# Edge-conditioned graph network: four message passes with layer norms

A Trainium2 kernel in raw Bass, and a series of changes to it. Each change is traced through the code, then its result is given.

The kernel makes four passes over 100352 padded edges in 98 groups of eight 128-edge tiles: a first pass that applies SiLU to the messages, then three passes whose edge weights go through a ReLU. For each group gpsimd gathers node rows into one of the two buffers of `xg`, the tensor engine turns edge features into per-edge weights in `w_ps`, and the vector engine multiplies, reduces and spreads the messages. The scalar engine builds most of the one-hot rows, and matmuls then scatter the messages into `acc`. The sync engine loads the edge features, which vector and scalar split into three bf16 parts, and stores the parts to DRAM for the passes to read. Every engine runs its own stream, and counted semaphores such as `prep`, `gathered`, `prod_done` and `scat_done` order reads and writes between them.

## The inputs

The reference program's inputs, by name, type and shape:

~~~text
x: float32 [3125, 16]
src: int32 [100000]
dst: int32 [100000]
edge_attr_16: float32 [100000, 16]
edge_attr_8: float32 [100000, 8]
node_vec1: float32 [3125, 1]
L0_gnn_W_msg_tp: float32 [16, 8, 16]
L0_gnn_W_msg_lin: float32 [16, 16]
L0_gnn_W_upd_tp: float32 [16, 16, 16]
L0_gnn_W_upd_lin: float32 [16, 16]
L1_gnn_Wn1: float32 [16, 256]
L1_gnn_bn1: float32 [256]
L1_gnn_Wr1: float32 [16, 16]
L1_gnn_b1: float32 [16]
L1_gnn_Wn2: float32 [16, 256]
L1_gnn_bn2: float32 [256]
L1_gnn_Wr2: float32 [16, 16]
L1_gnn_b2: float32 [16]
L1_gnn_Wn3: float32 [16, 256]
L1_gnn_bn3: float32 [256]
L1_gnn_Wr3: float32 [16, 16]
L1_gnn_b3: float32 [16]
~~~

## The kernel

This version passes the check below.

~~~python
import concourse.bass as bass
from concourse import mybir
from contextlib import ExitStack
N_NODES, F = 3125, 16
N_EDGES, F_EDGE0 = 100000, 8
FF = F * F
LAYERS = 3
P = 128
LO = P // F
HI = 392
NODES = LO * HI
QUARTER = HI // 4
G = 8
TILES = 784
EDGES = TILES * P
GROUPS = TILES // G
ROUNDS = GROUPS // 2
HALF = G // 2
PAD_NODE = NODES - 1
ROWS0, ROWS = 6 * F_EDGE0, 6 * F
KROWS = 112
CH0 = 1568
CHUNKS0 = EDGES * F_EDGE0 // P // CH0
CH1 = EDGES * F // P // ROUNDS
EPS = 1e-5
NORM_MSG = float(1.0 / (F * F_EDGE0) ** 0.5)
NORM_UPD = float(1.0 / (F * F) ** 0.5)
NORM_LIN = float(1.0 / F ** 0.5)
ACT_TILES = ((1, 3, 4, 5, 6, 7), (2, 4, 5, 6, 7))
def upto(g, n, k):
    return (g + 2) * n + k
def gnn_kernel(nc, x_rows, x_t, src_i, dst_i, ea0, ea1, w0_rep, w_rep, w_sel0, w_sel, bd_msg, bd_upd,
               bd_root, bias_root, bd_tp, ident_d, iota_d, avg_d, out):
    f32, bf16, i32 = mybir.dt.float32, mybir.dt.bfloat16, mybir.dt.int32
    ALU, ACT, AX = mybir.AluOpType, mybir.ActivationFunctionType, mybir.AxisListType
    table = nc.dram_tensor("node_table", [NODES, F], f32, kind="Internal").ap()
    parts0 = nc.dram_tensor("edge_parts0", [ROWS0, EDGES], bf16, kind="Internal").ap()
    parts1 = nc.dram_tensor("edge_parts1", [ROWS, EDGES], bf16, kind="Internal").ap()
    ctx = ExitStack()
    with ctx:
        def sb(name, shape, dt=f32):
            return ctx.enter_context(nc.sbuf_tensor(name, shape, dt))
        def pb(name, shape, dt=f32):
            return ctx.enter_context(nc.psum_tensor(name, shape, dt))
        def sem(name):
            return ctx.enter_context(nc.semaphore(name))
        ident = sb("ident", [P, P])
        iota = sb("iota", [P, HI])
        avg = sb("avg", [P, P])
        zeros = sb("zeros", [P, HI], bf16)
        eps = sb("eps", [P, 1])
        bdm = sb("bdm", [P, P])
        bdu = sb("bdu", [P, P])
        bdr = sb("bdr", [P, LAYERS, P])
        bdr_now = sb("bdr_now", [P, P])
        br = sb("br", [P, LAYERS])
        br_now = sb("br_now", [P, 1])
        bdt = sb("bdt", [P, LO * FF])
        wraw = sb("wraw", [KROWS, (LAYERS + 1) * FF])
        whi = sb("whi", [KROWS, (LAYERS + 1) * FF], bf16)
        wres = sb("wres", [KROWS, (LAYERS + 1) * FF])
        wmid = sb("wmid", [KROWS, (LAYERS + 1) * FF], bf16)
        wlow = sb("wlow", [KROWS, (LAYERS + 1) * FF], bf16)
        wpart = sb("wpart", [KROWS, (LAYERS + 1) * FF], bf16)
        wsel = sb("wsel", [KROWS, 6])
        w_now = sb("w_now", [KROWS, FF], bf16)
        idx = {k: sb("idx_" + k, [P, TILES + 2 * G], i32) for k in ("src", "dst")}
        tmp_i = sb("tmp_i", [P, TILES], i32)
        lo_f = sb("lo_f", [P, TILES])
        hi_f = {k: sb("hi_" + k, [P, TILES]) for k in ("src", "dst")}
        neg_hi = {k: sb("neg_hi_" + k, [P, TILES]) for k in ("src", "dst")}
        mask = {k: sb("mask_" + k, [P, TILES * LO], bf16) for k in ("src", "dst")}
        row_f = sb("row_f", [P, TILES])
        col_f = sb("col_f", [P, TILES])
        xs = sb("xs", [P, 2, CH0])
        xh = sb("xh", [P, 2, CH0], bf16)
        xm = sb("xm", [P, 2, CH0], bf16)
        xl = sb("xl", [P, 2, CH0], bf16)
        ys = sb("ys", [P, CH1])
        yh = sb("yh", [P, CH1], bf16)
        ym = sb("ym", [P, CH1], bf16)
        yl = sb("yl", [P, CH1], bf16)
        idx_now = sb("idx_now", [P, 2, G], i32)
        xg = sb("xg", [P, 2, G * F])
        ea = sb("ea", [KROWS, 2, G * P], bf16)
        prod = sb("prod", [P, 2, HALF * FF])
        msg = sb("msg", [P, 2, G * F])
        act_msg = sb("act_msg", [P, 2, G * F])
        spread = sb("spread", [P, 2, G * P])
        onehot = sb("onehot", [P, 2, G, HI])
        dist = sb("dist", [P, max(map(len, ACT_TILES)), HI])
        crow = sb("crow", [P, G * QUARTER], bf16)
        ccol = sb("ccol", [P, G * 32], bf16)
        x0_t = sb("x0_t", [P, HI])
        x1_t = sb("x1_t", [P, HI])
        h_t = sb("h_t", [P, HI])
        rc_t = sb("rc_t", [P, HI])
        y_t = sb("y_t", [P, HI])
        d_t = sb("d_t", [P, HI])
        sq_t = sb("sq_t", [P, HI])
        std_t = sb("std_t", [P, HI])
        out_t = sb("out_t", [P, HI])
        agg_t = sb("agg_t", [P, HI])
        agl_t = sb("agl_t", [P, HI])
        us_t = sb("us_t", [P, HI])
        agg_n = sb("agg_n", [QUARTER, 4 * P])
        u_n = sb("u_n", [QUARTER, 4 * P])
        us_n = sb("us_n", [QUARTER, 4 * P])
        rc_s = sb("rc_s", [QUARTER, 32])
        rc_n = sb("rc_n", [QUARTER, 4 * P])
        tab_n = sb("tab_n", [QUARTER, 4 * P])
        w_ps = [pb(f"w_ps{h}", [P, HALF * FF]) for h in range(2)]
        acc = pb("acc", [P, 512])
        cnt = pb("cnt", [P, 512])
        q0 = pb("q0", [P, 512])
        q1 = pb("q1", [P, 512])
        names = """gathers_begun loads loads_late idx_dst_in zeroed prep idx_ready prod_done red_done
            silu_done s_ready oh_dve oh_act dist_done w_done scat_done cnt_oh cnt_mm wsplit high sub1 mid
            sub2 ys_in y_high y_sub1 y_mid y_sub2 y_out table_written
            w_copied pass_done agg_ready agl_mm agl_ready aggn_tr aggn_ready tp_mm tp_prod tp_red
            us_ready us_tr ust_ready upd_mm y_ready mean_mm d_ready sq_ready var_mm std_ready
            rstd_ready ln_ready h_ready h_tr tab_ready rc_chain rcn_tr rct_ready root_mm
            scaled out_done"""
        S = {n: sem(n) for n in names.split()}
        chunk_in = [sem(f"chunk_in{b}") for b in range(2)]
        chunk_out = [sem(f"chunk_out{b}") for b in range(2)]
        gathered = [[sem(f"gathered{b}{h}") for h in range(2)] for b in range(2)]
        ea_in = [sem(f"ea_in{b}") for b in range(2)]
        block = ctx.enter_context(nc.Block())
        early = (
            (idx["src"][:], src_i), (iota[:], iota_d), (wsel[:, 0:3], w_sel0), (wsel[:, 3:6], w_sel), (wraw[:, 0:FF], w0_rep),
        )
        late = (
            (ident[:], ident_d), (avg[:], avg_d), (bdm[:], bd_msg), (bdu[:], bd_upd), (bdt[:], bd_tp),
            (bdr[:, 0, :], bd_root[0]), (bdr[:, 1, :], bd_root[1]), (bdr[:, 2, :], bd_root[2]),
            (br[:], bias_root), (x0_t[:], x_t), (wraw[:, FF:2 * FF], w_rep[0]),
            (wraw[:, 2 * FF:3 * FF], w_rep[1]), (wraw[:, 3 * FF:4 * FF], w_rep[2]),
        )
        EARLY, LATE = 16 * len(early), 16 * len(late)
        @block.sync
        def _(sp):
            def load_chunk(c):
                if c >= 2:
                    sp.wait_ge(S["sub2"], c - 1)
                sp.dma_start(xs[:, c % 2, :], ea0[:, c * CH0:(c + 1) * CH0]).then_inc(chunk_in[c % 2], 16)
            def store_parts(parts, high, mid, low, k, width, done):
                rows = parts.shape[0] // 6
                for n, part in enumerate((high, high, high, mid, mid, low)):
                    view = parts[n * rows:(n + 1) * rows, :].rearrange("i (q c) -> (i q) c", q=P // rows)
                    sp.dma_start(view[:, bass.ds(k * width, width)], part).then_inc(done, 16)
            sp.dma_start(idx["dst"][:], dst_i).then_inc(S["idx_dst_in"], 16)
            load_chunk(0)
            load_chunk(1)
            for dst, src in early:
                sp.dma_start(dst, src).then_inc(S["loads"], 16)
            for c in range(CHUNKS0):
                sp.wait_ge(S["sub2"], c + 1)
                b = c % 2
                store_parts(parts0, xh[:, b, :], xm[:, b, :], xl[:, b, :], c, CH0, chunk_out[b])
                if c + 2 < CHUNKS0:
                    load_chunk(c + 2)
            sp.dma_start(ys[:], ea1[:, 0:CH1]).then_inc(S["ys_in"], 16)
            for dst, src in late:
                sp.dma_start(dst, src).then_inc(S["loads_late"], 16)
            for b in range(2):
                sp.wait_ge(chunk_out[b], 96 * (CHUNKS0 // 2))
            sp.wait_ge(S["zeroed"], 1)
            def load_group(parts, rows, g, local, b):
                sp.wait_ge(S["w_done"], upto(g, 2, 0) - 2)
                sp.dma_start(ea[0:rows, b, :], parts[:, bass.ds(local * (G * P), G * P)]).then_inc(ea_in[b], 16)
            with sp.Fori(0, ROUNDS) as i:
                for b in range(2):
                    load_group(parts0, ROWS0, i * 2 + b, i * 2 + b, b)
                sp.wait_ge(S["y_sub2"], i + 1)
                store_parts(parts1, yh[:], ym[:], yl[:], i, CH1, S["y_out"])
                sp.dma_start(ys[:], ea1[:, bass.ds(i * CH1 + CH1, CH1)]).then_inc(S["ys_in"], 16)
            sp.wait_ge(S["y_out"], 96 * ROUNDS)
            sp.wait_ge(S["ys_in"], 16 * ROUNDS + 16)
            with sp.Fori(0, LAYERS) as l:
                with sp.Fori(0, ROUNDS) as i:
                    for b in range(2):
                        load_group(parts1, ROWS, l * GROUPS + i * 2 + (GROUPS + b), i * 2 + b, b)
                sp.wait_ge(S["tab_ready"], l + 2)
                sp.dma_start(table.rearrange("(p n) f -> p (n f)", n=32), tab_n[:]).then_inc(S["table_written"], 16)
            sp.wait_ge(S["ln_ready"], 2)
            sp.dma_start(out, out_t[:]).then_inc(S["out_done"], 16)
            sp.wait_ge(S["table_written"], 16 * (LAYERS + 1))
            sp.wait_ge(S["out_done"], 16)
        @block.gpsimd
        def _(pool):
            def gather_group(rows, g, u, turn, b):
                for h in range(2):
                    if h == 0:
                        pool.wait_ge(S["idx_ready"], turn)
                    pool.wait_ge(S["prod_done"], upto(g, 2, h + 1) - 4)
                    pool.sem_inc(S["gathers_begun"], 1)
                    for t in range(h * HALF, (h + 1) * HALF):
                        pool.indirect_dma_start(
                            out=xg[:, b, t * F:(t + 1) * F], out_offset=None, in_=rows,
                            in_offset=bass.IndirectOffsetOnAxis(ap=idx_now[:, b, t:t + 1], axis=0),
                        ).then_inc(gathered[b][h], 16)
            with pool.Fori(0, ROUNDS) as i:
                for b in range(2):
                    gather_group(x_rows, i * 2 + b, i, i * 2 + (b + 1), b)
            with pool.Fori(0, LAYERS) as l:
                with pool.Fori(0, ROUNDS) as i:
                    pool.wait_ge(S["table_written"], l * 16 + 16)
                    for b in range(2):
                        gather_group(table, l * GROUPS + i * 2 + (GROUPS + b), l * ROUNDS + i + ROUNDS,
                                     l * (GROUPS + 2) + i * 2 + (GROUPS + 2 + b + 1), b)
        @block.vector
        def _(dve):
            for n, k in (("prod_done", 4), ("red_done", 4), ("s_ready", 4), ("oh_dve", 2), ("cnt_oh", 2)):
                dve.sem_inc(S[n], k)
            nc.vector.memset(ea[:], 0.0).then_inc(S["prep"], 1)
            nc.vector.memset(zeros[:], 0.0)
            nc.vector.memset(eps[:], EPS)
            dve.wait_ge(S["prep"], 1)
            nc.vector.memset(ea[96:KROWS, :, :], 1.0).then_inc(S["zeroed"], 1)
            for c in range(CHUNKS0):
                b = c % 2
                dve.wait_ge(S["high"], c + 1)
                nc.vector.tensor_tensor(xs[:, b, :], xs[:, b, :], xh[:, b, :], ALU.subtract).then_inc(S["sub1"], 1)
                dve.wait_ge(S["mid"], c + 1)
                if c >= 2:
                    dve.wait_ge(chunk_out[b], 96 * (c // 2))
                nc.vector.tensor_tensor(xl[:, b, :], xs[:, b, :], xm[:, b, :], ALU.subtract).then_inc(S["sub2"], 1)
            dve.wait_ge(S["loads"], EARLY)
            dve.wait_ge(S["idx_dst_in"], 16)
            made = [1]
            def link(ins):
                made[0] += 1
                ins.then_inc(S["prep"], 1)
                dve.wait_ge(S["prep"], made[0])
            def split_weights(a, b_, k):
                link(nc.vector.tensor_copy(whi[:, a:b_], wraw[:, a:b_]))
                link(nc.vector.tensor_tensor(wres[:, a:b_], wraw[:, a:b_], whi[:, a:b_], ALU.subtract))
                link(nc.vector.tensor_copy(wmid[:, a:b_], wres[:, a:b_]))
                link(nc.vector.tensor_tensor(wlow[:, a:b_], wres[:, a:b_], wmid[:, a:b_], ALU.subtract))
                link(nc.vector.tensor_scalar(wpart[:, a:b_], whi[:, a:b_], wsel[:, k:k + 1], None, ALU.mult))
                for part, j in ((wmid, 1), (wlow, 2)):
                    link(nc.vector.scalar_tensor_tensor(out=wpart[:, a:b_], in0=part[:, a:b_], scalar=wsel[:, k + j:k + j + 1],
                                                        in1=wpart[:, a:b_], op0=ALU.mult, op1=ALU.add))
            split_weights(0, FF, 0)
            nc.vector.tensor_copy(w_now[:], wpart[:, 0:FF]).then_inc(S["wsplit"], 1)
            iota_lo = iota[:, 0:LO].unsqueeze(1).broadcast_to([P, TILES, LO])
            for k in ("src", "dst"):
                link(nc.vector.tensor_scalar(tmp_i[:], idx[k][:, 0:TILES], 3, None, ALU.arith_shift_right))
                link(nc.vector.tensor_copy(hi_f[k][:], tmp_i[:]))
                link(nc.vector.tensor_scalar(neg_hi[k][:], hi_f[k][:], -1.0, None, ALU.mult))
                link(nc.vector.tensor_scalar(tmp_i[:], idx[k][:, 0:TILES], LO - 1, None, ALU.bitwise_and))
                link(nc.vector.tensor_copy(lo_f[:], tmp_i[:]))
                link(nc.vector.tensor_tensor(mask[k][:].rearrange("p (t a) -> p t a", a=LO),
                                             lo_f[:].unsqueeze(2).broadcast_to([P, TILES, LO]), iota_lo, ALU.is_equal))
            link(nc.vector.tensor_scalar(tmp_i[:], idx["dst"][:, 0:TILES], 5, None, ALU.arith_shift_right))
            link(nc.vector.tensor_copy(row_f[:], tmp_i[:]))
            link(nc.vector.tensor_scalar(tmp_i[:], idx["dst"][:, 0:TILES], 31, None, ALU.bitwise_and))
            link(nc.vector.tensor_copy(col_f[:], tmp_i[:]))
            def products(g, u, b, h, relu):
                dve.wait_ge(gathered[b][h], u * (16 * HALF) + 16 * HALF)
                dve.wait_ge(S["w_done"], upto(g, 2, h + 1))
                dve.wait_ge(S["red_done"], upto(g, 2, h + 1) - 2)
                w = w_ps[h][:].rearrange("p (i o) -> p i o", o=F)
                xin = xg[:, b, h * HALF * F:(h + 1) * HALF * F].unsqueeze(2).broadcast_to([P, HALF * F, F])
                o = prod[:, h, :].rearrange("p (i o) -> p i o", o=F)
                if relu:
                    ins = nc.vector.scalar_tensor_tensor(out=o, in0=w, scalar=0.0, in1=xin, op0=ALU.max, op1=ALU.mult)
                else:
                    ins = nc.vector.tensor_tensor(o, w, xin, ALU.mult)
                ins.then_inc(S["prod_done"], 1)
            def reduce_half(g, b, h, free):
                dve.wait_ge(S["prod_done"], upto(g, 2, h + 1))
                dve.wait_ge(free, upto(g, 2, h + 1) - 4)
                nc.vector.tensor_reduce(
                    out=msg[:, b, h * HALF * F:(h + 1) * HALF * F].rearrange("p (t o) -> p t o", o=F),
                    in_=prod[:, h, :].rearrange("p (t i o) -> p t o i", i=F, o=F), axis=AX.X, op=ALU.add,
                ).then_inc(S["red_done"], 1)
            def one_hots(g, local, b, which, tiles):
                dve.wait_ge(S["scat_done"], upto(g, 1, 0) - 1)
                for t in tiles:
                    ins = nc.vector.tensor_scalar(onehot[:, b, t, :], iota[:], hi_f[which][:, bass.ds(local * G + t, 1)],
                                                  None, ALU.is_equal)
                ins.then_inc(S["oh_dve"], 1)
            def spread_half(g, local, b, h, which, source, ready):
                dve.wait_ge(ready, upto(g, 2, h + 1))
                nc.vector.tensor_tensor(
                    spread[:, b, h * HALF * P:(h + 1) * HALF * P].rearrange("p (t a o) -> p t a o", a=LO, o=F),
                    mask[which][:, bass.ds(local * (G * LO) + h * HALF * LO, HALF * LO)].rearrange("p (t a) -> p t a", a=LO)
                    .unsqueeze(3).broadcast_to([P, HALF, LO, F]),
                    source[:, b, h * HALF * F:(h + 1) * HALF * F].rearrange("p (t o) -> p t o", o=F)
                    .unsqueeze(2).broadcast_to([P, HALF, LO, F]),
                    ALU.mult).then_inc(S["s_ready"], 1)
            def group(g, u, local, b, which, first_pass):
                free = S["silu_done"] if first_pass else S["s_ready"]
                tiles = [t for t in range(G) if t not in ACT_TILES[0 if first_pass else 1]]
                one_hots(g, local, b, which, tiles)
                if first_pass and b == 0:
                    dve.wait_ge(S["y_high"], u + 1)
                    nc.vector.tensor_tensor(ys[:], ys[:], yh[:], ALU.subtract).then_inc(S["y_sub1"], 1)
                products(g, u, b, 0, not first_pass)
                products(g, u, b, 1, not first_pass)
                reduce_half(g, b, 0, free)
                reduce_half(g, b, 1, free)
                if first_pass:
                    if b == 0:
                        dve.wait_ge(S["y_mid"], u + 1)
                        nc.vector.tensor_tensor(yl[:], ys[:], ym[:], ALU.subtract).then_inc(S["y_sub2"], 1)
                    dve.wait_ge(S["cnt_mm"], g + 1)
                    for o, f, w in ((crow, row_f, QUARTER), (ccol, col_f, 32)):
                        ins = nc.vector.tensor_tensor(
                            o[:].rearrange("p (t w) -> p t w", w=w),
                            f[:, bass.ds(local * G, G)].unsqueeze(2).broadcast_to([P, G, w]),
                            iota[:, 0:w].unsqueeze(1).broadcast_to([P, G, w]), ALU.is_equal)
                    ins.then_inc(S["cnt_oh"], 1)
                for h in range(2):
                    spread_half(g, local, b, h, which, act_msg if first_pass else msg,
                                S["silu_done"] if first_pass else S["red_done"])
            with dve.Fori(0, ROUNDS) as i:
                for b in range(2):
                    group(i * 2 + b, i, i * 2 + b, b, "src", True)
            dve.wait_ge(S["loads_late"], LATE)
            split_weights(FF, (LAYERS + 1) * FF, 3)
            dve.wait_ge(S["pass_done"], 1)
            nc.vector.tensor_scalar(rc_s[:], cnt[0:QUARTER, 0:32], 1.0, None, ALU.max).then_inc(S["rc_chain"], 1)
            dve.wait_ge(S["rc_chain"], 1)
            nc.vector.reciprocal(rc_s[:], rc_s[:]).then_inc(S["rc_chain"], 1)
            dve.wait_ge(S["rc_chain"], 2)
            nc.vector.tensor_copy(rc_n[:].rearrange("p (m f) -> p m f", f=F),
                                  rc_s[:].unsqueeze(2).broadcast_to([QUARTER, 32, F])).then_inc(S["rc_chain"], 1)
            dve.wait_ge(S["aggn_ready"], 1)
            for k in range(8):
                h = k % 2
                dve.wait_ge(S["tp_mm"], k + 1)
                if k >= 2:
                    dve.wait_ge(S["tp_red"], k - 1)
                nc.vector.tensor_tensor(
                    prod[0:QUARTER, h, :].rearrange("p (i o) -> p i o", o=F),
                    w_ps[h][0:QUARTER, :].rearrange("p (i o) -> p i o", o=F),
                    agg_n[:, k * HALF * F:(k + 1) * HALF * F].unsqueeze(2).broadcast_to([QUARTER, HALF * F, F]),
                    ALU.mult).then_inc(S["tp_prod"], 1)
                dve.wait_ge(S["tp_prod"], k + 1)
                nc.vector.tensor_reduce(
                    out=u_n[:, k * HALF * F:(k + 1) * HALF * F].rearrange("p (t o) -> p t o", o=F),
                    in_=prod[0:QUARTER, h, :].rearrange("p (t i o) -> p t o i", i=F, o=F), axis=AX.X,
                    op=ALU.add).then_inc(S["tp_red"], 1)
            dve.wait_ge(S["upd_mm"], 1)
            nc.vector.scalar_tensor_tensor(out=y_t[:], in0=q0[:, 0:HI], scalar=NORM_LIN, in1=x0_t[:],
                                           op0=ALU.mult, op1=ALU.add).then_inc(S["scaled"], 1)
            dve.wait_ge(S["scaled"], 1)
            nc.vector.tensor_tensor(y_t[:], y_t[:], x0_t[:], ALU.add).then_inc(S["y_ready"], 1)
            def layer_norm(n, to):
                dve.wait_ge(S["mean_mm"], n)
                nc.vector.tensor_tensor(d_t[:], y_t[:], q0[:, 0:HI], ALU.subtract).then_inc(S["d_ready"], 1)
                dve.wait_ge(S["std_ready"], n)
                nc.vector.reciprocal(std_t[:], std_t[:]).then_inc(S["rstd_ready"], 1)
                dve.wait_ge(S["rstd_ready"], n)
                nc.vector.tensor_tensor(to[:], d_t[:], std_t[:], ALU.mult).then_inc(S["ln_ready"], 1)
            layer_norm(1, x1_t)
            dve.wait_ge(S["ln_ready"], 1)
            nc.vector.tensor_copy(h_t[:], x1_t[:]).then_inc(S["h_ready"], 1)
            with dve.Fori(0, LAYERS) as l:
                with dve.Fori(0, ROUNDS) as i:
                    for b in range(2):
                        group(l * GROUPS + i * 2 + (GROUPS + b), l * ROUNDS + i + ROUNDS, i * 2 + b, b, "dst", False)
                dve.wait_ge(S["rct_ready"], 1)
                dve.wait_ge(S["root_mm"], l + 1)
                nc.vector.tensor_tensor(y_t[:], acc[:, 0:HI], rc_t[:], ALU.mult).then_inc(S["scaled"], 1)
                dve.wait_ge(S["scaled"], l + 2)
                nc.vector.scalar_tensor_tensor(out=h_t[:], in0=q0[:, 0:HI], scalar=br_now[:], in1=y_t[:],
                                               op0=ALU.add, op1=ALU.add).then_inc(S["h_ready"], 1)
            dve.wait_ge(S["h_ready"], LAYERS + 1)
            nc.vector.tensor_tensor(y_t[:], h_t[:], x1_t[:], ALU.add).then_inc(S["y_ready"], 1)
            layer_norm(2, out_t)
        @block.scalar
        def _(act):
            for n, k in (("oh_act", 2), ("silu_done", 4)):
                act.sem_inc(S[n], k)
            def copy_indices(which, local, b):
                nc.scalar.activation(idx_now[:, b, :], idx[which][:, bass.ds(local * G, G)], ACT.Copy).then_inc(S["idx_ready"], 1)
            act.wait_ge(S["idx_dst_in"], 16)
            for b in range(2):
                copy_indices("dst", b, b)
            for c in range(CHUNKS0):
                b = c % 2
                act.wait_ge(chunk_in[b], 16 * (c // 2 + 1))
                if c >= 2:
                    act.wait_ge(chunk_out[b], 96 * (c // 2))
                nc.scalar.activation(xh[:, b, :], xs[:, b, :], ACT.Copy).then_inc(S["high"], 1)
                act.wait_ge(S["sub1"], c + 1)
                nc.scalar.activation(xm[:, b, :], xs[:, b, :], ACT.Copy).then_inc(S["mid"], 1)
            act.wait_ge(S["loads"], EARLY)
            act.wait_ge(S["prep"], 5 + 12 + 4)
            def one_hots(g, before, local, b, which, tiles, between=None):
                act.wait_ge(S["oh_act"], upto(g, 1, 0))
                act.wait_ge(S["loads"], EARLY)
                for j, t in enumerate(tiles):
                    nc.scalar.activation(dist[:, j, :], iota[:], ACT.Abs,
                                         bias=neg_hi[which][:, bass.ds(local * G + t, 1)]).then_inc(S["dist_done"], 1)
                if between:
                    between()
                act.wait_ge(S["scat_done"], upto(g, 1, 0) - 1)
                for j, t in enumerate(tiles):
                    act.wait_ge(S["dist_done"], before + (j + 1))
                    ins = nc.scalar.activation(onehot[:, b, t, :], dist[:, j, :], ACT.Relu, scale=-1.0, bias=1.0)
                ins.then_inc(S["oh_act"], 1)
            def silu_half(g, b, h):
                act.wait_ge(S["red_done"], upto(g, 2, h + 1))
                act.wait_ge(S["s_ready"], upto(g, 2, h + 1) - 4)
                nc.scalar.activation(act_msg[:, b, h * HALF * F:(h + 1) * HALF * F], msg[:, b, h * HALF * F:(h + 1) * HALF * F],
                                     ACT.Silu, scale=NORM_MSG).then_inc(S["silu_done"], 1)
            def next_indices(which, u, local, b):
                for h in range(2):
                    act.wait_ge(gathered[b][h], u * (16 * HALF) + 16 * HALF)
                act.wait_ge(S["idx_dst_in"], 16)
                copy_indices(which, local + 2, b)
            n0, n1 = map(len, ACT_TILES)
            with act.Fori(0, ROUNDS) as i:
                for b in range(2):
                    between = None
                    if b == 0:
                        act.wait_ge(S["ys_in"], i * 16 + 16)
                        act.wait_ge(S["y_out"], i * 96)
                        nc.scalar.activation(yh[:], ys[:], ACT.Copy).then_inc(S["y_high"], 1)
                        def between():
                            act.wait_ge(S["y_sub1"], i + 1)
                            nc.scalar.activation(ym[:], ys[:], ACT.Copy).then_inc(S["y_mid"], 1)
                    one_hots(i * 2 + b, (i * 2 + b) * n0, i * 2 + b, b, "src", ACT_TILES[0], between)
                    next_indices("dst", i, i * 2 + b, b)
                    for h in range(2):
                        silu_half(i * 2 + b, b, h)
            act.wait_ge(S["pass_done"], 1)
            nc.scalar.activation(agg_t[:], acc[:, 0:HI], ACT.Copy).then_inc(S["agg_ready"], 1)
            act.wait_ge(S["agl_mm"], 1)
            nc.scalar.activation(agl_t[:], q0[:, 0:HI], ACT.Copy, scale=NORM_LIN).then_inc(S["agl_ready"], 1)
            act.wait_ge(S["aggn_tr"], 1)
            nc.scalar.activation(agg_n[:], q1[0:QUARTER, :], ACT.Copy).then_inc(S["aggn_ready"], 1)
            act.wait_ge(S["rcn_tr"], 1)
            nc.scalar.activation(rc_t[:].rearrange("q (p c) -> q c p", c=4),
                                 q0[:, 0:HI].rearrange("q (c p) -> q c p", c=4), ACT.Copy).then_inc(S["rct_ready"], 1)
            act.wait_ge(S["tp_red"], 8)
            nc.scalar.activation(us_n[:], u_n[:], ACT.Silu, scale=NORM_UPD).then_inc(S["us_ready"], 1)
            act.wait_ge(S["us_tr"], 1)
            nc.scalar.activation(us_t[:].rearrange("q (p c) -> q c p", c=4),
                                 q1[:, 0:HI].rearrange("q (c p) -> q c p", c=4), ACT.Copy).then_inc(S["ust_ready"], 1)
            def layer_norm(n):
                act.wait_ge(S["d_ready"], n)
                nc.scalar.activation(sq_t[:], d_t[:], ACT.Square).then_inc(S["sq_ready"], 1)
                act.wait_ge(S["var_mm"], n)
                nc.scalar.activation(std_t[:], q1[:, 0:HI], ACT.Sqrt, bias=eps[:]).then_inc(S["std_ready"], 1)
            layer_norm(1)
            act.wait_ge(S["h_tr"], 1)
            nc.scalar.activation(tab_n[:], q1[0:QUARTER, :], ACT.Copy).then_inc(S["tab_ready"], 1)
            act.wait_ge(S["tab_ready"], 1)
            act.dma_start(table.rearrange("(p n) f -> p (n f)", n=32), tab_n[:]).then_inc(S["table_written"], 16)
            with act.Fori(0, LAYERS) as l:
                act.wait_ge(S["idx_ready"], l * (GROUPS + 2) + (GROUPS + 2))
                for b in range(2):
                    copy_indices("src", b, b)
                act.wait_ge(S["h_ready"], l + 1)
                act.wait_ge(S["loads"], EARLY)
                nc.scalar.activation(w_now[:], wpart[:, bass.ds(l * FF + FF, FF)], ACT.Copy)
                nc.scalar.activation(bdr_now[:], bdr[:].rearrange("p l c -> p (l c)")[:, bass.ds(l * P, P)], ACT.Copy)
                nc.scalar.activation(br_now[:], br[:, bass.ds(l, 1)], ACT.Copy).then_inc(S["w_copied"], 1)
                with act.Fori(0, ROUNDS) as i:
                    for b in range(2):
                        one_hots(l * GROUPS + i * 2 + (GROUPS + b), (l * GROUPS + i * 2 + b) * n1 + GROUPS * n0,
                                 i * 2 + b, b, "dst", ACT_TILES[1])
                        next_indices("src", l * ROUNDS + i + ROUNDS, i * 2 + b, b)
                act.wait_ge(S["h_tr"], l + 2)
                act.wait_ge(S["table_written"], l * 16 + 16)
                nc.scalar.activation(tab_n[:], q1[0:QUARTER, :], ACT.Copy).then_inc(S["tab_ready"], 1)
            layer_norm(2)
        @block.tensor
        def _(pe):
            for n, k in (("w_done", 4), ("scat_done", 2), ("cnt_mm", 1)):
                pe.sem_inc(S[n], k)
            pe.wait_ge(S["wsplit"], 1)
            def weights(g, u, b):
                pe.wait_ge(ea_in[b], u * 16 + 16)
                for h in range(2):
                    pe.wait_ge(S["prod_done"], upto(g, 2, h + 1) - 2)
                    for j in range(HALF):
                        t = h * HALF + j
                        last = nc.tensor.matmul(w_ps[h][:, j * FF:(j + 1) * FF], ea[:, b, t * P:(t + 1) * P],
                                                w_now[:], start=True, stop=True)
                    last.then_inc(S["w_done"], 1)
            def scatter(g, b, counts):
                if counts:
                    pe.wait_ge(S["cnt_oh"], upto(g, 1, 1))
                    for t in range(G):
                        last = nc.tensor.matmul(cnt[0:QUARTER, 0:32], crow[:, t * QUARTER:(t + 1) * QUARTER],
                                                ccol[:, t * 32:(t + 1) * 32], start=False, stop=False)
                    last.then_inc(S["cnt_mm"], 1)
                pe.wait_ge(S["oh_dve"], upto(g, 1, 1))
                pe.wait_ge(S["oh_act"], upto(g, 1, 1))
                for h in range(2):
                    pe.wait_ge(S["s_ready"], upto(g, 2, h + 1))
                    for t in range(h * HALF, (h + 1) * HALF):
                        last = nc.tensor.matmul(acc[:, 0:HI], spread[:, b, t * P:(t + 1) * P], onehot[:, b, t, :],
                                                start=False, stop=False)
                last.then_inc(S["scat_done"], 1)
            def edge_pass(g0, u0, counts):
                nc.tensor.matmul(acc[:, 0:HI], zeros[:, 0:P], zeros[:, 0:HI], start=True, stop=False)
                if counts:
                    nc.tensor.matmul(cnt[0:QUARTER, 0:32], zeros[:, 0:QUARTER], zeros[:, 0:32], start=True, stop=False)
                weights(g0, u0, 0)
                with pe.Fori(0, ROUNDS - 1) as i:
                    weights(i * 2 + g0 + 1, i + u0, 1)
                    scatter(i * 2 + g0, 0, counts)
                    weights(i * 2 + g0 + 2, i + u0 + 1, 0)
                    scatter(i * 2 + g0 + 1, 1, counts)
                weights(g0 + (GROUPS - 1), u0 + (ROUNDS - 1), 1)
                scatter(g0 + (GROUPS - 2), 0, counts)
                scatter(g0 + (GROUPS - 1), 1, counts)
                if counts:
                    nc.tensor.matmul(cnt[0:QUARTER, 0:32], zeros[:, 0:QUARTER], zeros[:, 0:32], start=False, stop=True)
                nc.tensor.matmul(acc[:, 0:HI], zeros[:, 0:P], zeros[:, 0:HI], start=False,
                                 stop=True).then_inc(S["pass_done"], 1)
            def to_rows(of, done):
                view = of[:].rearrange("q (p c) -> q c p", c=4)
                for c in range(4):
                    last = nc.tensor.transpose(q1[0:QUARTER, c * P:(c + 1) * P], view[:, c, :], ident[:])
                last.then_inc(done, 1)
            def to_columns(to, of, done):
                for c in range(4):
                    last = nc.tensor.transpose(to[:, c * QUARTER:(c + 1) * QUARTER], of[:, c * P:(c + 1) * P],
                                               ident[0:QUARTER, 0:QUARTER])
                last.then_inc(done, 1)
            def layer_norm(n):
                pe.wait_ge(S["y_ready"], n)
                nc.tensor.matmul(q0[:, 0:HI], avg[:], y_t[:], start=True, stop=True).then_inc(S["mean_mm"], 1)
                pe.wait_ge(S["sq_ready"], n)
                nc.tensor.matmul(q1[:, 0:HI], avg[:], sq_t[:], start=True, stop=True).then_inc(S["var_mm"], 1)
            x_view = x0_t[:].rearrange("q (p c) -> q c p", c=4)
            def transform(k):
                h = k % 2
                if k >= 2:
                    pe.wait_ge(S["tp_prod"], k - 1)
                for j in range(2):
                    at = h * HALF * FF + j * 512
                    last = nc.tensor.matmul(w_ps[h][0:QUARTER, j * 512:(j + 1) * 512], x_view[:, k // 2, :],
                                            bdt[:, at:at + 512], start=True, stop=True)
                last.then_inc(S["tp_mm"], 1)
            edge_pass(0, 0, True)
            pe.wait_ge(S["loads_late"], LATE)
            pe.wait_ge(S["prod_done"], upto(GROUPS - 1, 2, 2))
            transform(0)
            transform(1)
            pe.wait_ge(S["agg_ready"], 1)
            nc.tensor.matmul(q0[:, 0:HI], bdm[:], agg_t[:], start=True, stop=True).then_inc(S["agl_mm"], 1)
            pe.wait_ge(S["agl_ready"], 1)
            to_rows(agl_t, S["aggn_tr"])
            for k in range(2, 8):
                transform(k)
            pe.wait_ge(S["rc_chain"], 3)
            to_columns(q0, rc_n, S["rcn_tr"])
            pe.wait_ge(S["us_ready"], 1)
            to_columns(q1, us_n, S["us_tr"])
            pe.wait_ge(S["ust_ready"], 1)
            pe.wait_ge(S["rct_ready"], 1)
            nc.tensor.matmul(q0[:, 0:HI], bdu[:], us_t[:], start=True, stop=True).then_inc(S["upd_mm"], 1)
            layer_norm(1)
            pe.wait_ge(S["h_ready"], 1)
            to_rows(h_t, S["h_tr"])
            with pe.Fori(0, LAYERS) as l:
                pe.wait_ge(S["w_copied"], l + 1)
                edge_pass(l * GROUPS + GROUPS, l * ROUNDS + ROUNDS, False)
                nc.tensor.matmul(q0[:, 0:HI], bdr_now[:], h_t[:], start=True, stop=True).then_inc(S["root_mm"], 1)
                pe.wait_ge(S["h_ready"], l + 2)
                to_rows(h_t, S["h_tr"])
            pe.wait_ge(S["tab_ready"], LAYERS + 1)
            layer_norm(2)
def kernel(**inputs):
    import numpy as np
    import concourse.bacc as bacc
    from concourse.bass_utils import run_bass_kernel_spmd as run
    a = {k: np.asarray(v) for k, v in inputs.items()}
    f4 = np.float32
    def blocks(w):
        o = np.zeros((P, LO * w.shape[1]), w.dtype)
        for k in range(LO):
            o[k * F:(k + 1) * F, k * w.shape[1]:(k + 1) * w.shape[1]] = w
        return o
    def rows(w, bias=None):
        o = np.zeros((KROWS, FF), w.dtype)
        for k in range(6):
            o[k * w.shape[0]:(k + 1) * w.shape[0]] = w
        if bias is not None:
            o[96:99] = bias
        return o
    def select(r, bias):
        o = np.zeros((KROWS, 3), f4)
        for k, part in enumerate((0, 1, 2, 0, 1, 0)):
            o[k * r:(k + 1) * r, part] = 1.0
        if bias:
            o[96:99] = np.eye(3, dtype=f4)
        return o
    def indices(v):
        o = np.full(EDGES + 2 * G * P, PAD_NODE, np.int32)
        o[:N_EDGES] = v
        return np.ascontiguousarray(o.reshape(TILES + 2 * G, P).T)
    def flat(v):
        o = np.zeros((v.shape[1], EDGES), v.dtype)
        o[:, :N_EDGES] = v.T
        o = o.reshape(P, -1)
        return np.concatenate([o, np.zeros((P, CH1), v.dtype)], 1)
    x = np.zeros((NODES, F), a["x"].dtype)
    x[:N_NODES] = a["x"]
    tp0 = a["L0_gnn_W_msg_tp"].transpose(1, 0, 2).reshape(F_EDGE0, FF)
    upd = a["L0_gnn_W_upd_tp"].reshape(F, FF)
    layers = ("1", "2", "3")
    arrays = {
        "x_rows": x,
        "x_t": np.ascontiguousarray(x.reshape(HI, LO * F).T),
        "src": indices(a["src"]), "dst": indices(a["dst"]),
        "ea0": flat(a["edge_attr_8"]), "ea1": flat(a["edge_attr_16"]),
        "w0": rows(tp0),
        "w": np.stack([rows(a[f"L1_gnn_Wn{k}"], a[f"L1_gnn_bn{k}"]) for k in layers]),
        "sel0": select(F_EDGE0, False), "sel": select(F, True),
        "bd_msg": blocks(a["L0_gnn_W_msg_lin"]), "bd_upd": blocks(a["L0_gnn_W_upd_lin"]),
        "bd_root": np.stack([blocks(a[f"L1_gnn_Wr{k}"]) for k in layers]),
        "bias_root": np.ascontiguousarray(np.stack([np.tile(a[f"L1_gnn_b{k}"], LO) for k in layers]).T),
        "bd_tp": blocks(upd),
        "ident": np.eye(P, dtype=f4),
        "iota": np.tile(np.arange(HI, dtype=f4), (P, 1)),
        "avg": np.kron(np.eye(LO, dtype=f4), np.full((F, F), 1.0 / F, f4)),
    }
    arrays = {f"in_{k}": np.ascontiguousarray(v) for k, v in arrays.items()}
    nc = bacc.Bacc("TRN2", target_bir_lowering=False, num_devices=1)
    args = [nc.dram_tensor(k, v.shape, mybir.dt.from_np(v.dtype), kind="ExternalInput").ap() for k, v in arrays.items()]
    out = nc.dram_tensor("out_nodes", (P, HI), mybir.dt.float32, kind="ExternalOutput").ap()
    gnn_kernel(nc, *args, out)
    got = run(nc, [arrays], core_ids=[0]).results[0]["out_nodes"]
    return np.ascontiguousarray(got.T.reshape(NODES, F)[:N_NODES])
~~~

## The check

Each version is built for the chip and then run in the instruction-level simulator with its race detector on. The run must end, and the outputs must be finite and agree with the reference within bounds. A version can fail by a data race (a PSUM bank conflict among them), a semaphore race, a deadlock, NaN or inf, wrong values, a read of memory that it has not written, or a refusal by the build. The simulator fills memory that was never written with NaN and refuses most reads of bytes that still belong to an earlier tile.

## Change 1, to the kernel above

~~~diff
--- before.py
+++ after.py
@@ -26,6 +26,7 @@
 NORM_MSG = float(1.0 / (F * F_EDGE0) ** 0.5)
 NORM_UPD = float(1.0 / (F * F) ** 0.5)
 NORM_LIN = float(1.0 / F ** 0.5)
+PREP_STEPS = 1 + 7 + 12 + 4
 ACT_TILES = ((1, 3, 4, 5, 6, 7), (2, 4, 5, 6, 7))
 def upto(g, n, k):
     return (g + 2) * n + k
@@ -198,7 +199,7 @@
                         pool.indirect_dma_start(
                             out=xg[:, b, t * F:(t + 1) * F], out_offset=None, in_=rows,
                             in_offset=bass.IndirectOffsetOnAxis(ap=idx_now[:, b, t:t + 1], axis=0),
-                        ).then_inc(gathered[b][h], 16)
+                        ).then_inc(gathered[b][h], 32 if t==6 else 16)
             with pool.Fori(0, ROUNDS) as i:
                 for b in range(2):
                     gather_group(x_rows, i * 2 + b, i, i * 2 + (b + 1), b)
@@ -256,6 +257,7 @@
             link(nc.vector.tensor_copy(row_f[:], tmp_i[:]))
             link(nc.vector.tensor_scalar(tmp_i[:], idx["dst"][:, 0:TILES], 31, None, ALU.bitwise_and))
             link(nc.vector.tensor_copy(col_f[:], tmp_i[:]))
+            assert made[0] == PREP_STEPS
             def products(g, u, b, h, relu):
                 dve.wait_ge(gathered[b][h], u * (16 * HALF) + 16 * HALF)
                 dve.wait_ge(S["w_done"], upto(g, 2, h + 1))
@@ -389,7 +391,7 @@
                 act.wait_ge(S["sub1"], c + 1)
                 nc.scalar.activation(xm[:, b, :], xs[:, b, :], ACT.Copy).then_inc(S["mid"], 1)
             act.wait_ge(S["loads"], EARLY)
-            act.wait_ge(S["prep"], 5 + 12 + 4)
+            act.wait_ge(S["prep"], PREP_STEPS)
             def one_hots(g, before, local, b, which, tiles, between=None):
                 act.wait_ge(S["oh_act"], upto(g, 1, 0))
                 act.wait_ge(S["loads"], EARLY)
~~~

The change adds a constant `PREP_STEPS` with an assert, uses it in the scalar engine's wait on `prep`, and makes the gather of tile 6 add 32 to `gathered[b][h]` instead of 16. Two things are to be checked: whether `prep` reaches `PREP_STEPS` by the links before the assert, and whether each threshold waited for on `gathered[b][1]` implies that all four gathers of that half have landed in `xg`.

`made` starts at 1 for the increment of the `ea` memset. `split_weights(0, FF, 0)` calls `link` seven times, the loop over `("src", "dst")` six times per key, and the `row_f` and `col_f` lines four times, so `made[0]` is 24 at the assert. Each `link` adds one to `prep` and waits for the new count, so `prep` reaches `PREP_STEPS`.

Half 1 gathers tiles 4 to 7, which now add 16, 16, 32 and 16, or 80 a trip. `products` waits for `u * (16 * HALF) + 16 * HALF`, which is 64 at `u` = 0. Tiles 4, 5 and 6 make 64, and so do 5, 6 and 7. The Trainium skill's page "DMA: Bandwidth & Descriptors" states that nothing orders DMAs across the 16 engines.

The wait can therefore pass while one 16-column slice of `xg[:, 0, 64:128]` has not landed. The surplus grows: four trips leave 320, the whole threshold for `u` = 4. `next_indices` uses the same thresholds before it overwrites `idx_now`.

Verdict: it fails with a semaphore race.

Result: the version failed with a semaphore race.

~~~text
SemaphoreRace: DVE (I-557) waits for semaphore $166 gathered01 >= 64, which can be met by Pool (I-276) (incremented it to 16), Pool (I-279) (incremented it to 32), Pool (I-282) (incremented it to 64) and also by Pool (I-279) (incremented it to 32), Pool (I-282) (incremented it to 64), Pool (I-285) (incremented it to 80): on hardware the wait may pass after either.
~~~

## Change 2, to the kernel above

~~~diff
--- before.py
+++ after.py
@@ -213,7 +213,7 @@
             for n, k in (("prod_done", 4), ("red_done", 4), ("s_ready", 4), ("oh_dve", 2), ("cnt_oh", 2)):
                 dve.sem_inc(S[n], k)
             nc.vector.memset(ea[:], 0.0).then_inc(S["prep"], 1)
-            nc.vector.memset(zeros[:], 0.0)
+            nc.vector.memset(zeros[:], 0.0); nc.vector.memset(xg[:], 0.0)
             nc.vector.memset(eps[:], EPS)
             dve.wait_ge(S["prep"], 1)
             nc.vector.memset(ea[96:KROWS, :, :], 1.0).then_inc(S["zeroed"], 1)
~~~

The change adds a vector-engine memset of the whole of `xg` to zero, between the memsets of `zeros` and `eps`. Two things are to be checked: whether a semaphore orders the memset of `xg` against the first `indirect_dma_start` writes into `xg`, and whether every element of `xg` that `products` reads was last written by a gather counted in `gathered[b][h]`.

The vector engine's stream opens with `dve.sem_inc(S[n], k)`, which puts `prod_done` at 4. Then come the `ea` memset, which increments `prep`, the `zeros` memset, and the `xg` memset, which carries no `then_inc`. On gpsimd the first gather waits for `idx_ready` at 1, raised by `copy_indices` behind the load counted in `idx_dst_in`, and for `prod_done` at `upto(0, 2, 1) - 4` = 1. The four halves of the first trip ask for 1, 2, 3 and 4, so the opening 4 meets them all before the memset begins. The Trainium skill's page "Trainium Architecture — The Big Picture" says engines run in parallel and synchronize only through semaphores, and neither count covers the memset. It and the gathers write the same bytes of `xg` unordered.

`products` waits for 64 on `gathered[b][h]`, four gathers of 16. That count proves that the gathers landed, and says nothing of when the memset wrote. A memset that lands second leaves zeros where `products` expects node rows.

Verdict: it fails with a data race.

Result: the version failed with a data race.

~~~text
RaceCondition: Single-core race (core 0)
WRITE(xg) without proper synchronization with prior op WRITE(xg) which is DVE instruction #3, but this WRITE is only synchronized with DVE instructions through #0. The current op is SDMA packets on SWDGE queue 0 (qPoolDynamic) engines 0,1,2,3,4,5,6,7,8,9,10,11,12,13,14,15 (#0 on engine 0).
Prior Instruction I-441 : DVE Memset out=[dt.float32@xg_set:[[256, 128], [1, 256]]] mode=Const constant=0 
Current Instruction I-260 :  PL DMACopy out=[dt.float32@xg_set:[[256, 128], [1, 16]]] in=[dt.float32@in_x_rows_set:[[16, 3136], [1, 16]], dt.int32@idx_now_set:[[16, 128], [1, 1]], R[Pool_last_index_258]] queue=qPoolDynamic mode=Copy oob_is_err=True cce_op=AluOpType.bypass single_packet=False ant_dge_precooked=False  update:S[gathered00]+=16
~~~

## Change 3, to the kernel above

~~~diff
--- before.py
+++ after.py
@@ -26,6 +26,7 @@
 NORM_MSG = float(1.0 / (F * F_EDGE0) ** 0.5)
 NORM_UPD = float(1.0 / (F * F) ** 0.5)
 NORM_LIN = float(1.0 / F ** 0.5)
+PREP_STEPS = 1 + 7 + 12 + 4
 ACT_TILES = ((1, 3, 4, 5, 6, 7), (2, 4, 5, 6, 7))
 def upto(g, n, k):
     return (g + 2) * n + k
@@ -256,6 +257,7 @@
             link(nc.vector.tensor_copy(row_f[:], tmp_i[:]))
             link(nc.vector.tensor_scalar(tmp_i[:], idx["dst"][:, 0:TILES], 31, None, ALU.bitwise_and))
             link(nc.vector.tensor_copy(col_f[:], tmp_i[:]))
+            assert made[0] == PREP_STEPS
             def products(g, u, b, h, relu):
                 dve.wait_ge(gathered[b][h], u * (16 * HALF) + 16 * HALF)
                 dve.wait_ge(S["w_done"], upto(g, 2, h + 1))
@@ -389,7 +391,7 @@
                 act.wait_ge(S["sub1"], c + 1)
                 nc.scalar.activation(xm[:, b, :], xs[:, b, :], ACT.Copy).then_inc(S["mid"], 1)
             act.wait_ge(S["loads"], EARLY)
-            act.wait_ge(S["prep"], 5 + 12 + 4)
+            act.wait_ge(S["prep"], PREP_STEPS)
             def one_hots(g, before, local, b, which, tiles, between=None):
                 act.wait_ge(S["oh_act"], upto(g, 1, 0))
                 act.wait_ge(S["loads"], EARLY)
~~~

The change names the sum 1 + 7 + 12 + 4 `PREP_STEPS`, asserts that `made[0]` equals it after the `link` of `col_f`, and makes the scalar engine wait for it on `prep` in place of 5 + 12 + 4. Two things are to be checked: whether `made[0]` equals `PREP_STEPS` at the assert, and whether the vector engine can bring `prep` to that count without work the scalar engine does after the wait.

`made = [1]` accounts for the `ea` memset, whose `then_inc` takes `prep` to 1. `split_weights(0, FF, 0)` makes four links, then one for `wpart`, then two in its loop, seven in all. The loop over `("src", "dst")` makes six links per key, twelve in all, and the `row_f` and `col_f` lines make four. The sum is 24, so the assert holds, and each link increments `prep` once, so the semaphore follows `made[0]`.

Ahead of the links the vector engine waits for `high`, `mid`, `chunk_out`, `loads` and `idx_dst_in`. The scalar engine issues all four chunks of `high` and `mid` before its `prep` wait. The sync engine raises `chunk_out` by six stores of 16 once `sub2` shows the chunk split, and its five early loads follow two chunk loads that need no wait. Each link after that waits only for its own count. `prep` thus reaches 24 without any work that the scalar engine does after its wait, and the later `split_weights` only raises it to 31, which a `wait_ge` accepts.

Verdict: it passes the check.

Result: the version passed the check.
